# A change to a kernel

A Trainium2 kernel in raw Bass. Each change is traced through the code before it is run; then its result is given, and at the end why.

## The inputs

From the reference program:

~~~python
kernel_name = 'mk_conv_preact_d2_conv_nchw512_r4_0ec2b3'
~~~

The reference program's inputs, by name, type and shape:

~~~text
x: float32 [8, 128, 16, 16]
L0_conv_w_qkv: float32 [384, 128]
L0_conv_w_gate: float32 [4, 128]
L0_conv_b_gate: float32 [4]
L1_conv_W_qkv: float32 [128, 128]
L1_conv_b_qkv: float32 [128]
L1_conv_W_proj: float32 [128, 128]
L1_conv_b_proj: float32 [128]
~~~

## The kernel

This version passes the check below. Parts that the changes do not touch are left out, as marked.

~~~python
from contextlib import ExitStack
import concourse.bass as bass
from concourse import mybir
P = 128
B, H, W = 8, 16, 16
N = H * W
DIL = (1, 2, 4, 8)
ND = len(DIL)
CD = P // ND
HEADS = 2
HD = CD // HEADS
KK = 9
PHASES = 2
SLOTS = B // PHASES
QP = N // 4
QR = H // 4
GC = 4
H1 = 4
HD1 = P // H1
# ... lines 20 to 31 stand in the diff
AX = mybir.AxisListType
W_QKV, W_GATE, W_1, W_1T, W_PT, W_B1, W_BP, W_B1R, W_BG, W_END = 0, 384, 388, 516, 644, 772, 773, 774, 902, 906
C_ID, C_GRP, C_RED, C_BLK, C_DIL, C_END = 0, 128, 256, 384, 512, 516
def columns(d, ci):
    co = (ci - 1) * d
    return max(0, -co), min(W, W - co), co
def pieces(s):
    d = DIL[s]
    if PAD[s]:
        return [(3, 0, 1, 0, 0, 0, d, H)]
    return [(1, 1, 0, 0, 0, 0, 0, H), (2, 0, 2, d, -d, 0, d, H - d)]
def row_offsets(s, j):
# ... lines 44 to 49 stand in the diff
    ro = (ri - 1) * DIL[s]
    return max(0, -ro), min(H, H - ro)
def view(t, offset, dims):
    return bass.AP(t, offset, [[t[:].ap[0][0], P]] + [list(x) for x in dims if x[1] > 1])
def build(nc, x, wpack, consts, selc, out):
    with ExitStack() as ctx:
        def sb(name, shape):
            return ctx.enter_context(nc.sbuf_tensor(name, shape, F32))
        def sem(name):
            return ctx.enter_context(nc.semaphore(name))
        xt = sb("xt", [P, B, N])
        xn = sb("xn", [P, B, N])
        wp = sb("wp", [P, W_END])
        cs = sb("cs", [P, C_END])
        sel = sb("sel", [P, 4, ND, P])
        q = sb("q", [P, ND, PHASES, N])
        k = [sb(f"k{s}", [P, PHASES, ROWS[s], W]) for s in range(ND)]
        v = [sb(f"v{s}", [P, PHASES, ROWS[s], W]) for s in range(ND)]
        qk = [sb(f"qk{s}", [P, KK, N]) for s in range(ND)]
        pv = [sb(f"pv{s}", [P, KK, N]) for s in range(ND)]
        acc = sb("acc", [P, PHASES, ND, N])
        shifted = sb("shifted", [P, KK, QP])
        expd = sb("expd", [P, KK, QP])
        prob = sb("prob", [P, PHASES, KK, QP])
        smax = sb("smax", [P, QP])
        ssum = sb("ssum", [P, QP])
        srec = sb("srec", [P, QP])
        bst = sb("bst", [P, B, 6])
        mv = sb("mv", [P, B, 2])
        msq = sb("msq", [P, B])
        gst = sb("gst", [P, B, 2])
        gsq = sb("gsq", [P, B])
        gvar = sb("gvar", [P, B])
# ... lines 83 to 88 stand in the diff
        gsh = sb("gsh", [P, PHASES, ND])
        gex = sb("gex", [P, PHASES, ND])
        gpick = sb("gpick", [P, PHASES, ND])
        gmax = sb("gmax", [P, PHASES])
        gsum = sb("gsum", [P, PHASES])
        grec = sb("grec", [P, PHASES])
# ... lines 95 to 117 stand in the diff
        sel_zeroed = sem("sel_zeroed")
        sel_loaded = sem("sel_loaded")
        halo_zeroed = sem("halo_zeroed")
        dve_settled = sem("dve_settled")
        mhalf_set = sem("mhalf_set")
        stats_ready = sem("stats_ready")
        gstats_ready = sem("gstats_ready")
        nbias_ready = sem("nbias_ready")
# ... lines 126 to 131 stand in the diff
        gexp_ready = sem("gexp_ready")
        proj_ready = sem("proj_ready")
        proj_copied = sem("proj_copied")
        qk_ready = sem("qk_ready")
        scores_ready = sem("scores_ready")
        shift_ready = sem("shift_ready")
        exp_ready = sem("exp_ready")
        prob_ready = sem("prob_ready")
# ... lines 140 to 145 stand in the diff
        pT_ready = sem("pT_ready")
        pT_copied = sem("pT_copied")
        att_ready = sem("att_ready")
        ashift_ready = sem("ashift_ready")
        aexp_ready = sem("aexp_ready")
        ablk_ready = sem("ablk_ready")
        mT_ready = sem("mT_ready")
        mT_copied = sem("mT_copied")
        mwT_ready = sem("mwT_ready")
        mwT_copied = sem("mwT_copied")
        fin_ready = sem("fin_ready")
# ... lines 157 to 167 stand in the diff
            xv = x.rearrange("b c n -> c b n")
            for i in range(4):
                sp.dma_start(xt[:, 2 * i:2 * i + 2, :], xv[:, 2 * i:2 * i + 2, :]).then_inc(x_loaded[i], 16)
            sp.wait_ge(sel_zeroed, 1)
# ... lines 172 to 180 stand in the diff
            nc.gpsimd.memset(mhalf[:], -0.5).then_inc(mhalf_set, 1)
            nc.gpsimd.memset(sel[:], 0.0).then_inc(sel_zeroed, 1)
            for s in range(ND):
                if PAD[s]:
                    for t in (k[s], v[s]):
                        for r in (0, PAD[s] + H):
                            last = nc.gpsimd.memset(t[:, :, r:r + PAD[s], :], 0.0)
            last.then_inc(halo_zeroed, 1)
            pool.wait_ge(var_ready, 1)
# ... lines 190 to 228 stand in the diff
                    dst = (k, v)[kind - 1][s][:, :, PAD[s]:PAD[s] + H, :]
                    nc.scalar.copy(dst, src.rearrange("p (h r c) -> p h r c", h=PHASES, c=W)).then_inc(proj_copied, 1)
            act.wait_ge(gshift_ready, 1)
            nc.scalar.activation(gex[:], gsh[:], ACT.Exp).then_inc(gexp_ready, 1)
            for ph in range(PHASES):
                act.wait_ge(shift_ready, ph + 1)
# ... lines 235 to 254 stand in the diff
            def link(ins):
                settled[0] += 1
                ins.then_inc(dve_settled, 1)
                dve.wait_ge(dve_settled, settled[0])
            for s, d in enumerate(DIL):
                t = qk[s][:].rearrange("p (a i) (r c) -> p a (i r) c", i=3, c=W)
                nc.vector.memset(t[:, 0, :, 0:d], 0.0)
                last = nc.vector.memset(t[:, 2, :, W - d:W], 0.0)
            link(last)
            for s, d in enumerate(DIL):
                if not PAD[s]:
                    t = qk[s][:].rearrange("p (a i) n -> p a i n", i=3)
# ... lines 267 to 285 stand in the diff
                link(nc.vector.tensor_tensor(gsq[:, bs], gst[:, bs, 0], gst[:, bs, 0], ALU.mult))
                nc.vector.scalar_tensor_tensor(out=gvar[:, bs], in0=gst[:, bs, 1], scalar=EPS, in1=gsq[:, bs],
                                               op0=ALU.add, op1=ALU.subtract).then_inc(var_ready, 1)
            def norm_bias(bs, g):
# ... lines 290 to 302 stand in the diff
                dst = pexp[:, ph, :].rearrange("p (i j h) -> p i j h", j=SLOTS, h=HEADS)
                nc.vector.tensor_copy(dst, view(pooled, ph, [[0, P // (SLOTS * HEADS)], [PHASES, SLOTS], [0, HEADS]])
                                      ).then_inc(pexp_ready, 1)
            def gate_shift():
                dve.wait_ge(glog_ready, 1)
                bg = wp[:, W_BG:W_BG + ND]
                link(nc.vector.tensor_tensor(glog[:], ps[:, ST, 32:32 + PHASES * ND].rearrange("p (h s) -> p h s", s=ND),
                                             view(wp, W_BG, [[0, PHASES], [1, ND]]), ALU.add))
                link(nc.vector.tensor_reduce(gmax[:], glog[:], AX.X, ALU.max))
                nc.vector.tensor_tensor(gsh[:], glog[:], view(gmax, 0, [[1, PHASES], [0, ND]]),
                                        ALU.subtract).then_inc(gshift_ready, 1)
            def gate_pick():
                dve.wait_ge(gexp_ready, 1)
                link(nc.vector.tensor_reduce(gsum[:], gex[:], AX.X, ALU.add))
                link(nc.vector.reciprocal(grec[:], gsum[:]))
# ... lines 318 to 337 stand in the diff
                if ph:
                    dve.wait_ge(exp_ready, ph)
                nc.vector.tensor_tensor(shifted[:], view(ps, 512 * SC, [[QP, KK], [1, QP]]),
                                        view(smax, 0, [[0, KK], [1, QP]]), ALU.subtract).then_inc(shift_ready, 1)
            def softmax_divide(ph):
                dve.wait_ge(exp_ready, ph + 1)
                link(nc.vector.tensor_reduce(ssum[:], view(expd, 0, [[1, QP], [QP, KK]]), AX.X, ALU.add))
                link(nc.vector.reciprocal(srec[:], ssum[:]))
                nc.vector.scalar_tensor_tensor(out=prob[:, ph, :, :], in0=expd[:], scalar=gate[:, ph:ph + 1],
                                               in1=view(srec, 0, [[0, KK], [1, QP]]), op0=ALU.mult, op1=ALU.mult
                                               ).then_inc(prob_ready, 1)
            def multiply_pv(ph, s, part):
                ci = CENTRE_FIRST[part]
                c = 12 * ph + 3 * s + part
                if c == 0:
                    dve.wait_ge(proj_copied, len(tiles))
                dve.wait_ge(spread_ready, c + 1)
                if ph and part == 0:
                    dve.wait_ge(added, ADDS * (s + 1))
                c0, c1, co = columns(DIL[s], ci)
                nc_ = c1 - c0
                for n, ri, dri, r0, dr, a0, da, rows in pieces(s):
                    o = view(pv[s], (3 * ci + ri) * N + r0 * W + c0, [[dri * N + dr * W, n], [W, rows], [1, nc_]])
                    if ci == 1 and n == 1:
                        o = view(acc, (ph * ND + s) * N, [[W, rows], [1, nc_]])
                    a = view(ps, 1024 * (c % 2) + 64 * r0 + W * ri + c0, [[W * dri + 64 * dr, n], [64, rows], [1, nc_]])
# ... lines 364 to 439 stand in the diff
                return nc.tensor.matmul(o, w, m, start=start, stop=stop)
# ... lines 441 to 468 stand in the diff
                    for j in range(4):
                        last = mm(ps[32 * j:32 * j + 32, bank, 0:(b - a) * QP].rearrange("p (o n) -> p o n", n=QP), w,
                                  qk[s][:, a:b, QP * j:QP * j + QP], start=(s == 0), stop=(s == ND - 1))
                last.then_inc(scores_ready, 1)
# ... lines 473 to 478 stand in the diff
                        pe.wait_ge(pv_ready, c - 1)
                    c0, c1, _ = columns(DIL[s], ci)
                    for j in range(4):
                        i0, i1 = row_offsets(s, j)
                        dims = lambda slot, row: [[slot, i1 - i0], [row, QR], [1, c1 - c0]]
                        o = view(ps, 1024 * (c % 2) + 64 * QR * j + W * i0 + c0, dims(W, 64))
# ... lines 485 to 560 stand in the diff
    from concourse.bass_utils import run_bass_kernel_spmd
    def get(name):
        return np.asarray(inputs[name])
    w1, b1 = get("L1_conv_W_qkv"), get("L1_conv_b_qkv")
    wpack = np.concatenate([
        get("L0_conv_w_qkv").T, get("L0_conv_w_gate").T, w1, w1.T, get("L1_conv_W_proj").T, b1[:, None],
        get("L1_conv_b_proj")[:, None], np.broadcast_to(b1, (P, P)), np.broadcast_to(get("L0_conv_b_gate"), (P, ND))],
        axis=1)
    p = np.arange(P)
    score = np.arange(32)
    head_of = 2 * (p // CD) + p % CD // HD
    reduce_ = np.zeros((P, ND, 32), np.float32)
    for s in range(ND):
        reduce_[p, s, 8 * s + head_of] = 1
    consts = np.concatenate([
        np.eye(P, dtype=np.float32), (p[:, None] // GC == p // GC).astype(np.float32) / GC, reduce_.reshape(P, -1),
        (p[:, None] // HD1 == p // HD1).astype(np.float32),
        (p[:, None] % 32 // 8 == np.arange(ND)).astype(np.float32)], axis=1)
    selc = np.zeros((32, ND, P), np.float32)
    for s in range(ND):
        selc[:, s, :] = score[:, None] == 8 * s + head_of
    arrays = {"x_dram": np.ascontiguousarray(get("x").reshape(B, P, N)),
# ... lines 583 to 585 left out
    args = [nc.dram_tensor(n, a.shape, mybir.dt.from_np(a.dtype), kind="ExternalInput").ap() for n, a in arrays.items()]
    out = nc.dram_tensor("out_dram", (B, P, N), F32, kind="ExternalOutput").ap()
    build(nc, *args, out)
    r = run_bass_kernel_spmd(nc, [arrays], core_ids=[0])
    return r.results[0]["out_dram"].reshape(B, P, H, W)
~~~

## The check

Each version is built for the chip and then run in the instruction-level simulator with its race detector on. The run must end, and the outputs must be finite and agree with the reference within bounds. A version can fail by a data race, a semaphore race, a deadlock, NaN or inf, wrong values, a read of memory that it has not written, or a refusal by the build. The simulator fills memory that was never written with NaN and refuses most reads of bytes that still belong to an earlier tile.

## Change 1, to the kernel above

~~~diff
--- before.py
+++ after.py
@@ -20,12 +20,22 @@
 PAD = [d if d < 4 else 0 for d in DIL]
 ROWS = [H + 2 * p for p in PAD]
 EPS = 1e-5
-ADDS = KK - 1
-CENTRE_FIRST = (1, 0, 2)
-SECOND_AFTER = (1, 2, 3, 5, 7, 8, 10)
-SECOND_PE = ((0, 1), (2, 3), (4,), (5, 6))
 SCALE0 = float(HD) ** -0.5
 SCALE1 = float(N) ** -0.5
+CENTRE_FIRST = (1, 0, 2)
+GB = 2
+GROUPS = B // GB
+NORM_ON_ACT = (1, 3, 5)
+def pipelined(steps, first_skip=0):
+    skip = first_skip or [0] * GROUPS
+    order = [(t - g, g) for t in range(steps + GROUPS - 1) for g in range(GROUPS) if 0 <= t - g < steps]
+    return [(s, g) for s, g in order if s >= skip[g]]
+DVE_BETWEEN = {8: ((0, 0),), 9: ((0, 1),), 10: ((1, 0),), 11: ((1, 1), (2, 0))}
+DVE_SECOND = pipelined(7, [3, 2, 0, 0])
+PE_BETWEEN = {2: ((0, 0), (0, 1)), 3: ((1, 0), (1, 1))}
+PE_SECOND = pipelined(7, [2, 2, 0, 0])
+ACT_SECOND = pipelined(4)
+RSQRT_AFTER = ((1, 4), (1, 7))
 F32 = mybir.dt.float32
 ALU = mybir.AluOpType
 ACT = mybir.ActivationFunctionType
@@ -44,6 +54,14 @@
     if PAD[s]:
         return 0, 3
     return (0 if QR * j >= DIL[s] else 1), (3 if QR * j + DIL[s] < H else 2)
+def additions(s):
+    order = [(3 * ci + 1, 3 * ci + ri) for ci, ri in ((1, 0), (0, 0), (1, 2), (0, 2), (2, 0))]
+    order += [(4, 1), (7, 8), (4, 7)]
+    after = [None, None, 0, 1, None, 3, 4, 6]
+    return [(t, a, f) for (t, a), f in zip(order, after)]
+ADDS = len(additions(0))
+ADD_NEEDS = (1, 2, 2, 2, 3, 3, 3, 3)
+POOL_SUMS = (ND, 2)
 def valid_rows(s, ri):
     if PAD[s]:
         return 0, H
@@ -83,6 +101,7 @@
         mhalf = sb("mhalf", [P, B])
         rstd = sb("rstd", [P, B])
         nbias = sb("nbias", [P, B])
+        warm = sb("warm", [P, 1])
         pooled = sb("pooled", [P, B])
         pexp = sb("pexp", [P, PHASES, P])
         glog = sb("glog", [P, PHASES, ND])
@@ -95,23 +114,23 @@
         gsel = sb("gsel", [P, PHASES])
         gate = sb("gate", [P, PHASES])
         x1 = sb("x1", [P, B, N])
-        xn1 = sb("xn1", [P, SLOTS, N])
-        pT = sb("pT", [P, SLOTS, 2, P])
-        amax = sb("amax", [P, SLOTS])
-        ash = sb("ash", [P, SLOTS, HD1])
-        aex = sb("aex", [P, SLOTS, HD1])
-        asum = sb("asum", [P, SLOTS])
-        arec = sb("arec", [P, SLOTS])
-        anorm = sb("anorm", [P, SLOTS, HD1])
-        ablk = sb("ablk", [P, SLOTS, P])
-        mT = sb("mT", [P, SLOTS, P])
-        mwT = sb("mwT", [P, SLOTS, P])
-        obias = sb("obias", [P, SLOTS])
-        ot = sb("ot", [P, B, N])
+        xn1 = sb("xn1", [P, GROUPS, GB, N])
+        pT = sb("pT", [P, GROUPS, GB * 2, P])
+        amax = sb("amax", [P, GROUPS, GB])
+        ash = sb("ash", [P, GROUPS, GB, HD1])
+        aex = sb("aex", [P, GROUPS, GB, HD1])
+        asum = sb("asum", [P, GROUPS, GB])
+        arec = sb("arec", [P, GROUPS, GB])
+        anorm = sb("anorm", [P, GROUPS, GB, HD1])
+        ablk = sb("ablk", [P, GROUPS, GB, P])
+        mT = sb("mT", [P, GROUPS, GB, P])
+        mwT = sb("mwT", [P, GROUPS, GB, P])
+        obias = sb("obias", [P, GROUPS, GB])
         ps = ctx.enter_context(nc.psum_tensor("ps", [P, 8, 512], F32))
         SC = 4
         ST = 7
-        LP, LS = 4, 6
+        PROJ_BANKS = (0, 1, 2, 3, 6)
+        FIRST_BANK, SECOND_BANK = (4, 6, 0, 2), (5, 7, 1, 3)
         x_loaded = [sem(f"x_loaded{i}") for i in range(4)]
         w_loaded = sem("w_loaded")
         c_loaded = sem("c_loaded")
@@ -126,6 +145,7 @@
         var_ready = sem("var_ready")
         rstd_ready = sem("rstd_ready")
         xn_ready = sem("xn_ready")
+        xn_act_ready = sem("xn_act_ready")
         pexp_ready = sem("pexp_ready")
         glog_ready = sem("glog_ready")
         gshift_ready = sem("gshift_ready")
@@ -140,6 +160,7 @@
         spread_ready = sem("spread_ready")
         pv_ready = sem("pv_ready")
         added = sem("added")
+        dve_added = sem("dve_added")
         restored = sem("restored")
         obias_ready = sem("obias_ready")
         xn1_ready = sem("xn1_ready")
@@ -157,11 +178,21 @@
         out_ready = sem("out_ready")
         out_stored = sem("out_stored")
         ident = cs[:, C_ID:C_ID + P]
-        xph = xt[:].rearrange("p (j h) n -> p h j n", h=PHASES)
-        x1ph = x1[:].rearrange("p (j h) n -> p h j n", h=PHASES)
-        mvph = mv[:].rearrange("p (j h) t -> p h j t", h=PHASES)
+        def group(g):
+            first = PHASES * GB * (g % 2) + g // 2
+            return slice(first, first + PHASES * (GB - 1) + 1, PHASES)
+        def batch(g, i):
+            return group(g).start + PHASES * i
         tiles = [(kind, s) for s in range(ND) for kind in (0, 1)] + [(2, s) for s in range(ND)]
-        PROJ_BANKS = 6
+        def operands(ph, s, n, target, slot):
+            ci, ri = divmod(slot, 3)
+            c0, c1, _ = columns(DIL[s], ci)
+            r0, r1 = valid_rows(s, ri)
+            def rect(t):
+                return t.rearrange("p (r c) -> p r c", c=W)[:, r0:r1, c0:c1]
+            o = rect(acc[:, ph, s, :] if target == 4 else pv[s][:, target, :])
+            a = rect(pv[s][:, 4, :]) if n == 0 and PAD[s] else o
+            return o, a, rect(pv[s][:, slot, :])
         block = ctx.enter_context(nc.Block())
         @block.sync
         def _(sp):
@@ -172,9 +203,9 @@
             for j in range(4):
                 sp.dma_start(sel[32 * j:32 * j + 32, j, :, :], selc).then_inc(sel_loaded, 16)
             for n in range(B):
-                b = PHASES * (n % SLOTS) + n // SLOTS
+                b = batch(n // GB, n % GB)
                 sp.wait_ge(out_ready, n + 1)
-                sp.dma_start(out[b], ot[:, b, :]).then_inc(out_stored, 16)
+                sp.dma_start(out[b], x1[:, b, :]).then_inc(out_stored, 16)
             sp.wait_ge(out_stored, 16 * B)
         @block.gpsimd
         def _(pool):
@@ -190,39 +221,39 @@
             pool.wait_ge(mhalf_set, 1)
             nc.gpsimd.tensor_tensor(rstd[:], gvar[:], mhalf[:], ALU.pow).then_inc(rstd_ready, 1)
             def rsqrt(g):
-                bs = slice(g - 1, B, PHASES)
-                pool.wait_ge(var_ready, g + 1)
-                nc.gpsimd.tensor_tensor(rstd[:, bs], gvar[:, bs], mhalf[:, bs], ALU.pow).then_inc(rstd_ready, 1)
-            def add(s, ph, n, slot, first=None):
-                ci, ri = divmod(slot, 3)
-                c0, c1, _ = columns(DIL[s], ci)
-                r0, r1 = valid_rows(s, ri)
-                def rect(t):
-                    return t.rearrange("p (r c) -> p r c", c=W)[:, r0:r1, c0:c1]
-                total = rect(acc[:, ph, s, :])
-                if n:
-                    pool.wait_ge(added, ADDS * (ND * ph + s) + n)
-                src = total if first is None else rect(pv[s][:, first, :])
-                nc.gpsimd.tensor_tensor(total, src, rect(pv[s][:, slot, :]), ALU.add).then_inc(added, 1)
+                pool.wait_ge(var_ready, g + 2)
+                nc.gpsimd.tensor_tensor(rstd[:, group(g)], gvar[:, group(g)], mhalf[:, group(g)],
+                                        ALU.pow).then_inc(rstd_ready, 1)
+            base = 0
             for ph in range(PHASES):
-                for s in range(ND):
-                    if ph == 1 and s == 1:
-                        rsqrt(1)
-                    n = 0
-                    for part, ci in enumerate(CENTRE_FIRST):
-                        pool.wait_ge(pv_ready, 12 * ph + 3 * s + part + 1)
-                        for slot in (3 * ci, 3 * ci + 2) if ci == 1 else (3 * ci, 3 * ci + 1, 3 * ci + 2):
-                            add(s, ph, n, slot, first=4 if n == 0 and PAD[s] else None)
-                            n += 1
-            rsqrt(2)
+                for s in range(POOL_SUMS[ph]):
+                    for n, (target, slot, after) in enumerate(additions(s)):
+                        chunk = 12 * ph + 3 * s + ADD_NEEDS[n]
+                        if n == 0 or ADD_NEEDS[n] > ADD_NEEDS[n - 1]:
+                            pool.wait_ge(pv_ready, chunk)
+                        if after is not None:
+                            pool.wait_ge(added, base + after + 1)
+                        o, a, b = operands(ph, s, n, target, slot)
+                        nc.gpsimd.tensor_tensor(o, a, b, ALU.add).then_inc(added, 1)
+                        if ph == 1 and (s, n) in RSQRT_AFTER:
+                            rsqrt(RSQRT_AFTER.index((s, n)))
+                    base += ADDS
+            for g in range(len(RSQRT_AFTER), GROUPS):
+                rsqrt(g)
         @block.scalar
         def _(act):
             act.dma_start(wp[:], wpack).then_inc(w_loaded, 16)
             act.dma_start(cs[:], consts).then_inc(c_loaded, 16)
+            act.wait_ge(mhalf_set, 1)
+            nc.scalar.activation(warm[:], mhalf[:, 0:1], ACT.Exp)
+            act.wait_ge(nbias_ready, 1)
+            for b in NORM_ON_ACT:
+                nc.scalar.activation(xn[:, b, :], xt[:, b, :], ACT.Identity, bias=nbias[:, b:b + 1],
+                                     scale=rstd[:, b:b + 1]).then_inc(xn_act_ready, 1)
             act.wait_ge(halo_zeroed, 1)
             for n, (kind, s) in enumerate(tiles):
                 act.wait_ge(proj_ready, n + 1)
-                src = ps[:, n % PROJ_BANKS, :]
+                src = ps[:, PROJ_BANKS[n % len(PROJ_BANKS)], :]
                 if kind == 0:
                     nc.scalar.copy(q[:, s, :, :], src.rearrange("p (h n) -> p h n", h=PHASES)).then_inc(proj_copied, 1)
                 else:
@@ -235,20 +266,26 @@
                 if ph:
                     act.wait_ge(prob_ready, ph)
                 nc.scalar.activation(expd[:], shifted[:], ACT.Exp, scale=SCALE0).then_inc(exp_ready, 1)
-            for ph in range(PHASES):
-                act.wait_ge(nbias_ready, ph + 2)
-                if ph:
-                    act.wait_ge(fin_ready, SLOTS * ph)
-                for j in range(SLOTS):
-                    b = PHASES * j + ph
-                    nc.scalar.activation(xn1[:, j, :], x1[:, b, :], ACT.Identity, bias=nbias[:, b:b + 1],
+            def norm(g):
+                act.wait_ge(nbias_ready, g + 2)
+                for i in range(GB):
+                    b = batch(g, i)
+                    nc.scalar.activation(xn1[:, g, i, :], x1[:, b, :], ACT.Identity, bias=nbias[:, b:b + 1],
                                          scale=rstd[:, b:b + 1]).then_inc(xn1_ready, 1)
-                act.wait_ge(ashift_ready, ph + 1)
-                nc.scalar.activation(aex[:], ash[:], ACT.Exp, scale=SCALE1).then_inc(aexp_ready, 1)
-                act.wait_ge(mT_ready, ph + 1)
-                nc.scalar.copy(mT[:], ps[:, LS + 1, :].rearrange("p (j n) -> p j n", j=SLOTS)).then_inc(mT_copied, 1)
-                act.wait_ge(mwT_ready, ph + 1)
-                nc.scalar.copy(mwT[:], ps[:, LP, :].rearrange("p (j n) -> p j n", j=SLOTS)).then_inc(mwT_copied, 1)
+            def attention_exp(g):
+                act.wait_ge(ashift_ready, g + 1)
+                nc.scalar.activation(aex[:, g], ash[:, g], ACT.Exp, scale=SCALE1).then_inc(aexp_ready, 1)
+            def copy_fused(g):
+                act.wait_ge(mT_ready, g + 1)
+                nc.scalar.copy(mT[:, g], ps[:, FIRST_BANK[g], 0:GB * P].rearrange("p (i n) -> p i n", i=GB)
+                               ).then_inc(mT_copied, 1)
+            def copy_fused_projection(g):
+                act.wait_ge(mwT_ready, g + 1)
+                nc.scalar.copy(mwT[:, g], ps[:, SECOND_BANK[g], 0:GB * P].rearrange("p (i n) -> p i n", i=GB)
+                               ).then_inc(mwT_copied, 1)
+            steps = (norm, attention_exp, copy_fused, copy_fused_projection)
+            for step, g in ACT_SECOND:
+                steps[step](g)
         @block.vector
         def _(dve):
             settled = [0]
@@ -267,19 +304,17 @@
                     nc.vector.memset(t[:, :, 0, 0:d * W], 0.0)
                     last = nc.vector.memset(t[:, :, 2, (H - d) * W:N], 0.0)
             link(last)
-            def channel_stats(src, b0s, g):
-                for b in b0s:
-                    if g == 0 and b % 2 == 0:
+            def channel_stats(src, bs):
+                for b in range(B)[bs]:
+                    if src is xt and b % 2 == 0:
                         dve.wait_ge(x_loaded[b // 2], 16)
                     last = nc.vector.bn_stats(bst[:, b, :], src[:, b, :])
                 link(last)
-                for b in b0s:
+                for b in range(B)[bs]:
                     last = nc.vector.bn_aggr(mv[:, b, :], bst[:, b, :])
                 link(last)
-                bs = slice(b0s[0], B, b0s[1] - b0s[0])
                 link(nc.vector.tensor_tensor(msq[:, bs], mv[:, bs, 0], mv[:, bs, 0], ALU.mult))
                 nc.vector.tensor_tensor(mv[:, bs, 1], mv[:, bs, 1], msq[:, bs], ALU.add).then_inc(stats_ready, 1)
-                return bs
             def group_variance(bs, n, bank, g):
                 dve.wait_ge(gstats_ready, g + 1)
                 link(nc.vector.tensor_copy(gst[:, bs, :], ps[:, bank, 0:2 * n].rearrange("p (b t) -> p b t", t=2)))
@@ -290,13 +325,15 @@
                 dve.wait_ge(rstd_ready, g + 1)
                 nc.vector.scalar_tensor_tensor(out=nbias[:, bs], in0=gst[:, bs, 0], scalar=-1.0, in1=rstd[:, bs],
                                                op0=ALU.mult, op1=ALU.mult).then_inc(nbias_ready, 1)
-            every = channel_stats(xt, range(B), 0)
+            every = slice(0, B)
+            channel_stats(xt, every)
             group_variance(every, B, ST, 0)
             norm_bias(every, 0)
             dve.wait_ge(nbias_ready, 1)
             for b in range(B):
-                nc.vector.tensor_scalar(xn[:, b, :], xt[:, b, :], rstd[:, b:b + 1], nbias[:, b:b + 1],
-                                        ALU.mult, ALU.add).then_inc(xn_ready, 1)
+                if b not in NORM_ON_ACT:
+                    nc.vector.tensor_scalar(xn[:, b, :], xt[:, b, :], rstd[:, b:b + 1], nbias[:, b:b + 1],
+                                            ALU.mult, ALU.add).then_inc(xn_ready, 1)
             link(nc.vector.tensor_tensor(pooled[:], mv[:, :, 0], rstd[:], ALU.mult))
             link(nc.vector.tensor_tensor(pooled[:], pooled[:], nbias[:], ALU.add))
             for ph in range(PHASES):
@@ -318,20 +355,19 @@
                 link(nc.vector.tensor_tensor(gpick[:], gex[:], view(cs, C_DIL, [[0, PHASES], [1, ND]]), ALU.mult))
                 link(nc.vector.tensor_reduce(gsel[:], gpick[:], AX.X, ALU.add))
                 link(nc.vector.tensor_tensor(gate[:], gsel[:], grec[:], ALU.mult))
-            def multiply_qk(ph, s):
+            def multiply_qk(ph, s, ci):
                 if ph == 0:
                     dve.wait_ge(proj_copied, 2 * s + 2)
-                else:
+                elif ci == 0:
                     dve.wait_ge(scores_ready, s + 1)
-                for ci in range(3):
-                    c0, c1, co = columns(DIL[s], ci)
-                    nc_ = c1 - c0
-                    for n, ri, dri, r0, dr, a0, da, rows in pieces(s):
-                        o = view(qk[s], (3 * ci + ri) * N + r0 * W + c0, [[dri * N + dr * W, n], [W, rows], [1, nc_]])
-                        a = view(q, (s * PHASES + ph) * N + r0 * W + c0, [[dr * W, n], [W, rows], [1, nc_]])
-                        b = view(k[s], (ph * ROWS[s] + a0) * W + c0 + co, [[da * W, n], [W, rows], [1, nc_]])
-                        last = nc.vector.tensor_tensor(o, a, b, ALU.mult)
-                last.then_inc(qk_ready, 1)
+                c0, c1, co = columns(DIL[s], ci)
+                for n, ri, dri, r0, dr, a0, da, rows in pieces(s):
+                    o = view(qk[s], (3 * ci + ri) * N + r0 * W + c0, [[dri * N + dr * W, n], [W, rows], [1, c1 - c0]])
+                    a = view(q, (s * PHASES + ph) * N + r0 * W + c0, [[dr * W, n], [W, rows], [1, c1 - c0]])
+                    b = view(k[s], (ph * ROWS[s] + a0) * W + c0 + co, [[da * W, n], [W, rows], [1, c1 - c0]])
+                    last = nc.vector.tensor_tensor(o, a, b, ALU.mult)
+                if ci == 2:
+                    last.then_inc(qk_ready, 1)
             def softmax_shift(ph):
                 dve.wait_ge(scores_ready, ND * (ph + 1))
                 link(nc.vector.tensor_reduce(smax[:], view(ps, 512 * SC, [[1, QP], [QP, KK]]), AX.X, ALU.max))
@@ -364,76 +400,83 @@
                     b = view(v[s], (ph * ROWS[s] + a0) * W + c0 + co, [[da * W, n], [W, rows], [1, nc_]])
                     last = nc.vector.tensor_tensor(o, a, b, ALU.mult)
                 last.then_inc(pv_ready, 1)
-            batches = [range(ph, B, PHASES) for ph in range(PHASES)]
-            def first_residual(ph):
-                dve.wait_ge(restored, ph + 1)
-                for half in range(2):
-                    last = nc.vector.tensor_tensor(x1ph[:, ph, 2 * half:2 * half + 2, :],
-                                                   xph[:, ph, 2 * half:2 * half + 2, :],
-                                                   ps[:, LS + half, :].rearrange("p (j n) -> p j n", j=2), ALU.add)
-                link(last)
-                channel_stats(x1, batches[ph], ph + 1)
-            def copy_pT(ph):
-                for half in range(2):
-                    dve.wait_ge(pT_ready, SLOTS * ph + 2 * half + 2)
-                    nc.vector.tensor_tensor(pT[:, 2 * half:2 * half + 2, :, :].rearrange("p j t n -> p (j t) n"),
-                                            ps[:, LP + half, :].rearrange("p (a n) -> p a n", n=P),
-                                            view(wp, W_B1R, [[0, 4], [1, P]]), ALU.add).then_inc(pT_copied, 1)
-            def attention_shift(ph):
-                dve.wait_ge(att_ready, ph + 1)
-                att = ps[:, LS, 0:SLOTS * HD1].rearrange("p (j e) -> p j e", e=HD1)
-                link(nc.vector.tensor_reduce(amax[:], att, AX.X, ALU.max))
-                nc.vector.tensor_tensor(ash[:], att, view(amax, 0, [[1, SLOTS], [0, HD1]]),
+            def add_neighbours(ph, s):
+                done = ADDS * (s - POOL_SUMS[ph])
+                for n, (target, slot, after) in enumerate(additions(s)):
+                    if n == 0 or ADD_NEEDS[n] > ADD_NEEDS[n - 1]:
+                        dve.wait_ge(pv_ready, 12 * ph + 3 * s + ADD_NEEDS[n])
+                    if after is not None:
+                        dve.wait_ge(dve_added, done + after + 1)
+                    o, a, b = operands(ph, s, n, target, slot)
+                    nc.vector.tensor_tensor(o, a, b, ALU.add).then_inc(dve_added, 1)
+            def first_residual(g):
+                dve.wait_ge(restored, g + 1)
+                link(nc.vector.tensor_tensor(x1[:, group(g), :], xt[:, group(g), :],
+                                             ps[:, FIRST_BANK[g], :].rearrange("p (i n) -> p i n", i=GB), ALU.add))
+                channel_stats(x1, group(g))
+            def second_variance(g):
+                group_variance(group(g), GB, SECOND_BANK[g], g + 1)
+            def second_norm_bias(g):
+                norm_bias(group(g), g + 1)
+            def copy_pT(g):
+                dve.wait_ge(pT_ready, g + 1)
+                nc.vector.tensor_tensor(pT[:, g], ps[:, FIRST_BANK[g], :].rearrange("p (a n) -> p a n", n=P),
+                                        view(wp, W_B1R, [[0, 2 * GB], [1, P]]), ALU.add).then_inc(pT_copied, 1)
+            def attention_shift(g):
+                dve.wait_ge(att_ready, g + 1)
+                att = ps[:, SECOND_BANK[g], 0:GB * HD1].rearrange("p (i e) -> p i e", e=HD1)
+                link(nc.vector.tensor_reduce(amax[:, g], att, AX.X, ALU.max))
+                nc.vector.tensor_tensor(ash[:, g], att, view(amax, GB * g, [[1, GB], [0, HD1]]),
                                         ALU.subtract).then_inc(ashift_ready, 1)
-            def attention_divide(ph):
-                dve.wait_ge(aexp_ready, ph + 1)
-                link(nc.vector.tensor_reduce(asum[:], aex[:], AX.X, ALU.add))
-                link(nc.vector.reciprocal(arec[:], asum[:]))
-                link(nc.vector.tensor_tensor(anorm[:], aex[:], view(arec, 0, [[1, SLOTS], [0, HD1]]), ALU.mult))
-                nc.vector.tensor_tensor(ablk[:].rearrange("p j (h e) -> p j h e", h=H1),
-                                        view(anorm, 0, [[HD1, SLOTS], [0, H1], [1, HD1]]),
-                                        view(cs, C_BLK, [[0, SLOTS], [HD1, H1], [1, HD1]]),
+            def attention_divide(g):
+                dve.wait_ge(aexp_ready, g + 1)
+                link(nc.vector.tensor_reduce(asum[:, g], aex[:, g], AX.X, ALU.add))
+                link(nc.vector.reciprocal(arec[:, g], asum[:, g]))
+                link(nc.vector.tensor_tensor(anorm[:, g], aex[:, g], view(arec, GB * g, [[1, GB], [0, HD1]]), ALU.mult))
+                nc.vector.tensor_tensor(ablk[:, g].rearrange("p i (h e) -> p i h e", h=H1),
+                                        view(anorm, GB * HD1 * g, [[HD1, GB], [0, H1], [1, HD1]]),
+                                        view(cs, C_BLK, [[0, GB], [HD1, H1], [1, HD1]]),
                                         ALU.mult).then_inc(ablk_ready, 1)
-            def output_bias(ph):
-                dve.wait_ge(mwT_ready, ph + 1)
-                nc.vector.tensor_scalar(obias[:], ps[:, LP + 1, 0:SLOTS], wp[:, W_BP:W_BP + 1], None,
-                                        ALU.add).then_inc(obias_ready, 1)
-                dve.wait_ge(obias_ready, ph + 1)
-            def second_residual(ph):
-                for j in range(SLOTS):
-                    b = PHASES * j + ph
-                    dve.wait_ge(fin_ready, SLOTS * ph + (j // 2) * 2 + 2)
-                    nc.vector.scalar_tensor_tensor(out=ot[:, b, :], in0=ps[:, LS + j // 2, N * (j % 2):N * (j % 2) + N],
-                                                   scalar=obias[:, j:j + 1], in1=x1[:, b, :], op0=ALU.add,
+            def second_residual(g):
+                dve.wait_ge(mwT_ready, g + 1)
+                link(nc.vector.tensor_scalar(obias[:, g], ps[:, FIRST_BANK[g], GB * P:GB * P + GB],
+                                             wp[:, W_BP:W_BP + 1], None, ALU.add))
+                dve.wait_ge(fin_ready, g + 1)
+                for i in range(GB):
+                    b = batch(g, i)
+                    nc.vector.scalar_tensor_tensor(out=x1[:, b, :], in0=ps[:, SECOND_BANK[g], N * i:N * i + N],
+                                                   scalar=obias[:, g, i:i + 1], in1=x1[:, b, :], op0=ALU.add,
                                                    op1=ALU.add).then_inc(out_ready, 1)
-            def second_block(ph):
-                bs = slice(ph, B, PHASES)
-                return [lambda: first_residual(ph), lambda: group_variance(bs, SLOTS, LP, ph + 1),
-                        lambda: norm_bias(bs, ph + 1), lambda: copy_pT(ph), lambda: attention_shift(ph),
-                        lambda: attention_divide(ph), lambda: output_bias(ph), lambda: second_residual(ph)]
+            steps = (first_residual, second_variance, second_norm_bias, copy_pT, attention_shift, attention_divide,
+                     second_residual)
             for s in range(ND):
-                multiply_qk(0, s)
+                for ci in range(3):
+                    multiply_qk(0, s, ci)
             gate_shift()
-            multiply_qk(1, 0)
+            for ci in range(3):
+                multiply_qk(1, 0, ci)
             gate_pick()
             softmax_shift(0)
-            multiply_qk(1, 1)
+            multiply_qk(1, 1, 0)
             softmax_divide(0)
-            for s in range(ND):
-                for part in range(3):
-                    multiply_pv(0, s, part)
-                if s + 2 < ND:
-                    multiply_qk(1, s + 2)
-                if s == 2:
+            multiply_qk(1, 1, 1)
+            multiply_qk(1, 1, 2)
+            for c in range(12):
+                multiply_pv(0, c // 3, c % 3)
+                if c < 6:
+                    multiply_qk(1, 2 + c // 3, c % 3)
+                if c == 7:
                     softmax_shift(1)
-            softmax_divide(1)
-            second = second_block(0)
+                if c == 9:
+                    softmax_divide(1)
             for c in range(12):
                 multiply_pv(1, c // 3, c % 3)
-                if c in SECOND_AFTER:
-                    second.pop(0)()
-            for step in second + second_block(1):
-                step()
+                if c % 3 == 2 and c // 3 >= POOL_SUMS[1]:
+                    add_neighbours(1, c // 3)
+                for step, g in DVE_BETWEEN.get(c, ()):
+                    steps[step](g)
+            for step, g in DVE_SECOND:
+                steps[step](g)
         @block.tensor
         def _(pe):
             def mm(o, w, m, start=True, stop=True):
@@ -441,28 +484,30 @@
             pe.wait_ge(c_loaded, 16)
             pe.wait_ge(stats_ready, 1)
             mm(ps[:, ST, 0:2 * B], cs[:, C_GRP:C_GRP + P], mv[:].rearrange("p b t -> p (b t)")).then_inc(gstats_ready, 1)
-            pe.wait_ge(w_loaded, 16)
-            pe.wait_ge(xn_ready, B)
-            for n, (kind, s) in enumerate(tiles):
-                if n >= PROJ_BANKS:
-                    pe.wait_ge(proj_copied, n - PROJ_BANKS + 1)
+            def project(n):
+                kind, s = tiles[n]
+                bank = PROJ_BANKS[n % len(PROJ_BANKS)]
+                if n >= len(PROJ_BANKS):
+                    pe.wait_ge(proj_copied, n - len(PROJ_BANKS) + 1)
                 w0 = W_QKV + P * kind + CD * s
                 for j in range(SLOTS):
-                    last = mm(ps[32 * j:32 * j + 32, n % PROJ_BANKS, :], wp[:, w0:w0 + CD],
+                    if n == 0:
+                        done = [b for b in range(2 * j + 2) if b in NORM_ON_ACT]
+                        if done:
+                            pe.wait_ge(xn_act_ready, len(done))
+                        pe.wait_ge(xn_ready, 2 * j + 2 - len(done))
+                    last = mm(ps[32 * j:32 * j + 32, bank, :], wp[:, w0:w0 + CD],
                               xn[:, 2 * j:2 * j + 2, :].rearrange("p h n -> p (h n)"))
                 last.then_inc(proj_ready, 1)
-                if n == 7:
-                    pe.wait_ge(pexp_ready, PHASES)
-                    pe.wait_ge(var_ready, 1)
-                    for ph in range(PHASES):
-                        last = mm(ps[:, ST, 32 + ND * ph:32 + ND * ph + ND], pexp[:, ph, :], wp[:, W_GATE:W_GATE + ND])
-                    last.then_inc(glog_ready, 1)
+            def gate_logits():
+                pe.wait_ge(pexp_ready, PHASES)
+                pe.wait_ge(var_ready, 1)
+                for ph in range(PHASES):
+                    last = mm(ps[:, ST, 32 + ND * ph:32 + ND * ph + ND], pexp[:, ph, :], wp[:, W_GATE:W_GATE + ND])
+                last.then_inc(glog_ready, 1)
             def sum_scores(ph, s):
-                if s == 0:
-                    if ph:
-                        pe.wait_ge(shift_ready, ph)
-                    else:
-                        pe.wait_ge(proj_copied, len(tiles))
+                if s == 0 and ph:
+                    pe.wait_ge(shift_ready, ph)
                 pe.wait_ge(qk_ready, ND * ph + s + 1)
                 w = cs[:, C_RED + 32 * s:C_RED + 32 * s + 32]
                 for a, b, bank in ((0, 8, SC), (8, 9, SC + 1)):
@@ -473,6 +518,7 @@
             def spread(ph, s):
                 if s == 0:
                     pe.wait_ge(prob_ready, ph + 1)
+                    pe.wait_ge(proj_copied, len(tiles))
                 for part, ci in enumerate(CENTRE_FIRST):
                     c = 12 * ph + 3 * s + part
                     if c >= 2:
@@ -485,76 +531,82 @@
                         m = view(prob, (ph * KK + 3 * ci + i0) * QP + c0, dims(QP, W))
                         last = mm(o, sel[:, j, s, :], m)
                     last.then_inc(spread_ready, 1)
-            def restore(ph):
-                pe.wait_ge(added, ADDS * ND * (ph + 1))
-                if ph:
-                    pe.wait_ge(out_ready, SLOTS * ph)
-                for j in range(SLOTS):
+            def restore(g):
+                ph, first = g // 2, GB * (g % 2)
+                if g % 2 == 0:
+                    pe.wait_ge(added, ADDS * sum(POOL_SUMS[:ph + 1]))
+                    if POOL_SUMS[ph] < ND:
+                        pe.wait_ge(dve_added, ADDS * (ND - POOL_SUMS[ph]))
+                if g == 0:
+                    pe.wait_ge(shift_ready, PHASES)
+                if g == 2:
+                    pe.wait_ge(pv_ready, 12 * PHASES)
+                for i in range(GB):
                     for s in range(ND):
-                        last = mm(ps[32 * s:32 * s + 32, LS + j // 2, N * (j % 2):N * (j % 2) + N],
-                                  ident[:, 32 * j:32 * j + 32], acc[:, ph, s, :])
+                        last = mm(ps[32 * s:32 * s + 32, FIRST_BANK[g], N * i:N * i + N],
+                                  ident[:, 32 * (first + i):32 * (first + i) + 32], acc[:, ph, s, :])
                 last.then_inc(restored, 1)
-            def group_stats(ph):
-                pe.wait_ge(stats_ready, ph + 2)
-                if ph:
-                    pe.wait_ge(mwT_copied, ph)
-                else:
-                    pe.wait_ge(shift_ready, PHASES)
-                mm(ps[:, LP, 0:2 * SLOTS].rearrange("p (j t) -> p j t", t=2), cs[:, C_GRP:C_GRP + P],
-                   mvph[:, ph, :, :]).then_inc(gstats_ready, 1)
-            def project_tokens(ph):
-                pe.wait_ge(var_ready, ph + 2)
-                if ph:
-                    pe.wait_ge(obias_ready, ph)
-                for j in range(SLOTS):
-                    pe.wait_ge(xn1_ready, SLOTS * ph + j + 1)
+            def group_stats(g):
+                pe.wait_ge(stats_ready, g + 2)
+                if g == 1:
+                    pe.wait_ge(gexp_ready, 1)
+                mm(ps[:, SECOND_BANK[g], 0:2 * GB].rearrange("p (i t) -> p i t", t=2), cs[:, C_GRP:C_GRP + P],
+                   mv[:, group(g), :]).then_inc(gstats_ready, 1)
+            def project_tokens(g):
+                for i in range(GB):
+                    pe.wait_ge(xn1_ready, GB * g + i + 1)
                     for t in range(2):
-                        last = mm(ps[:, LP + j // 2, 256 * (j % 2) + P * t:256 * (j % 2) + P * t + P],
-                                  xn1[:, j, P * t:P * t + P], wp[:, W_1T:W_1T + P])
-                    last.then_inc(pT_ready, 1)
-            def attention(ph):
-                for j in range(SLOTS):
-                    if j % 2 == 0:
-                        pe.wait_ge(pT_copied, 2 * ph + j // 2 + 1)
+                        last = mm(ps[:, FIRST_BANK[g], N * i + P * t:N * i + P * t + P],
+                                  xn1[:, g, i, P * t:P * t + P], wp[:, W_1T:W_1T + P])
+                last.then_inc(pT_ready, 1)
+            def attention(g):
+                pe.wait_ge(pT_copied, g + 1)
+                for i in range(GB):
                     for t in range(2):
                         for h in range(H1):
-                            last = mm(ps[32 * h:32 * h + 32, LS, HD1 * j:HD1 * j + HD1], pT[:, j, t, HD1 * h:HD1 * h + HD1],
-                                      pT[:, j, t, HD1 * h:HD1 * h + HD1], start=(t == 0), stop=(t == 1))
+                            w = pT[:, g, 2 * i + t, HD1 * h:HD1 * h + HD1]
+                            last = mm(ps[32 * h:32 * h + 32, SECOND_BANK[g], HD1 * i:HD1 * i + HD1], w, w,
+                                      start=(t == 0), stop=(t == 1))
                 last.then_inc(att_ready, 1)
-            def fuse(ph):
-                pe.wait_ge(ablk_ready, ph + 1)
-                for j in range(SLOTS):
-                    last = mm(ps[:, LS + 1, P * j:P * j + P], ablk[:, j, :], wp[:, W_PT:W_PT + P])
+            def fuse(g):
+                pe.wait_ge(ablk_ready, g + 1)
+                for i in range(GB):
+                    last = mm(ps[:, FIRST_BANK[g], P * i:P * i + P], ablk[:, g, i, :], wp[:, W_PT:W_PT + P])
                 last.then_inc(mT_ready, 1)
-            def fuse_projection(ph):
-                pe.wait_ge(mT_copied, ph + 1)
-                for j in range(SLOTS):
-                    mm(ps[:, LP, P * j:P * j + P], wp[:, W_1:W_1 + P], mT[:, j, :])
-                for j in range(SLOTS):
-                    last = mm(ps[:, LP + 1, j:j + 1], mT[:, j, :], wp[:, W_B1:W_B1 + 1])
+            def fuse_projection(g):
+                pe.wait_ge(mT_copied, g + 1)
+                for i in range(GB):
+                    mm(ps[:, SECOND_BANK[g], P * i:P * i + P], wp[:, W_1:W_1 + P], mT[:, g, i, :])
+                for i in range(GB):
+                    last = mm(ps[:, FIRST_BANK[g], GB * P + i:GB * P + i + 1], mT[:, g, i, :], wp[:, W_B1:W_B1 + 1])
                 last.then_inc(mwT_ready, 1)
-            def finish(ph):
-                pe.wait_ge(mwT_copied, ph + 1)
-                for j in range(SLOTS):
-                    mm(ps[:, LS + j // 2, N * (j % 2):N * (j % 2) + N], mwT[:, j, :], xn1[:, j, :]).then_inc(fin_ready, 1)
-            second = [restore, group_stats, project_tokens, attention, fuse, fuse_projection, finish]
+            def finish(g):
+                pe.wait_ge(mwT_copied, g + 1)
+                for i in range(GB):
+                    last = mm(ps[:, SECOND_BANK[g], N * i:N * i + N], mwT[:, g, i, :], xn1[:, g, i, :])
+                last.then_inc(fin_ready, 1)
+            steps = (restore, group_stats, project_tokens, attention, fuse, fuse_projection, finish)
+            for n in range(8):
+                project(n)
+            gate_logits()
             for s in range(ND):
                 sum_scores(0, s)
+                project(8 + s)
+            sum_scores(1, 0)
             pe.wait_ge(sel_loaded, 64)
-            sum_scores(1, 0)
+            spread(0, 0)
             sum_scores(1, 1)
-            spread(0, 0)
             spread(0, 1)
             sum_scores(1, 2)
+            sum_scores(1, 3)
             spread(0, 2)
-            sum_scores(1, 3)
             spread(0, 3)
             for s in range(ND):
                 spread(1, s)
-                for step in SECOND_PE[s]:
-                    second[step](0)
-            for step in second:
-                step(1)
+                for step, g in PE_BETWEEN.get(s, ()):
+                    steps[step](g)
+            for step, g in PE_SECOND:
+                steps[step](g)
 def kernel(**inputs):
     import numpy as np
     import concourse.bacc as bacc
~~~

### Trace

1. The diff, in order.
- Constants: `GB = 2`, `GROUPS = 4`, `pipelined`, the DVE/PE/ACT schedules, `additions`, `ADD_NEEDS`, `POOL_SUMS = (4, 2)`.
- Buffers: `ot` goes; second-block buffers gain a group axis; `warm` is new. Banks: `PROJ_BANKS = (0,1,2,3,6)`, `FIRST_BANK`, `SECOND_BANK`.
- Semaphores: `xn_act_ready` and `dve_added` are new. Helpers: `group`, `batch`, `operands`.
- Sync: output comes from `x1`. Pool: add tree and `rsqrt`. Scalar: warm-up, three normalisations, grouped steps.
- Vector: `xn` on five batches, `multiply_qk` by `ci`, `add_neighbours`, grouped steps.
- Tensor: `project(n)`, `gate_logits`, grouped steps; two waits at the head of the projections are removed.

2. Group indices. `group(g)` gives batches {0,2}, {4,6}, {1,3}, {5,7}. The slice stop is `first + 3`, so it yields two entries. `restore(3)` has `ph = 1, first = 2`, giving identity columns 64 and 96, that is slots 2 and 3, batches 5 and 7. The store loop uses `batch(n // 2, n % 2)`, and `second_residual` runs at t = 6 + g, so `out_ready` rises in that order. The indices agree.

3. Schedules. `DVE_BETWEEN` runs steps 0, 1, 2 of group 0 and 0, 1 of group 1, matching skips [3, 2, 0, 0]. `PE_BETWEEN` runs steps 0, 1 of groups 0 and 1, matching [2, 2, 0, 0]. No step is lost or repeated.

4. Could the vector and tensor queues wait on each other? At c = 8, `first_residual(0)` needs `restored` 1, issued after spread(1,2); its last chunk, 20, needs `pv_ready` 19, reached at c = 6. At c = 10, `second_variance(0)` needs `gstats_ready` 2, after spread(1,3); chunk 23 needs `pv_ready` 22, met at c = 9. At c = 11, `norm_bias` needs `rstd_ready` 2 from Pool, which needs `var_ready` 2, raised at c = 10. In the tail, project_tokens(0) needs that bias, then restore(2) needs `added` 48 and `dve_added` 16, all raised by c = 11. No cycle there. In phase 0, sum_scores(1,3) precedes spread(0,2), and `multiply_qk(1, 3, 2)` runs at c = 5, before c = 6 needs that spread. That order also progresses.

5. The add tree gives (4,3), (1,0), (4,5), (1,2), (7,6), (4,1), (7,8), (4,7). Does (4,1) see (1,2) finished? Its wait is `base + 4`, covering entries 0 to 3. The last waits `base + 7`. `ADD_NEEDS` 1, 2, 2, 2, 3 fits the centre, left, right order. Unpadded s = 2 writes its centre to `acc`, and `operands` takes `a = o` there. Phase 1 overwrites `pv[s]` only after `added >= 8 * (s + 1)`. The tree holds.

6. PSUM. The groups own banks {4,5}, {6,7}, {0,1}, {2,3}. Bank 4 is freed by `shift_ready` 2; bank 6 by the `proj_copied` 12 wait in `spread`; bank 7 by `gexp_ready`, after `glog` was read; banks 0 to 3 by `pv_ready` 24. Inside a group, `project_tokens` follows the linked residual through `xn1_ready`; `attention` follows `pT_copied`; `fuse` follows `ablk_ready`; `fuse_projection` follows `mT_copied`. The scalar copy of `mwT` and the vector `obias` read use different banks. In `attention` slot i = 0 finishes both t matmuls before i = 1 starts, so cleared bits do no harm. These reuses are ordered.

7. The split normalisation. Vector writes batches 0, 2, 4, 6, 7; scalar writes 1, 3, 5. At j = 0 the tensor engine waits `xn_act_ready` 1 and `xn_ready` 1 (batches 1, 0); at j = 1, 2 and 2; at j = 2, 3 and 3; at j = 3, 3 and 5. Each pair is present before its matmul. `warm` reads `mhalf` after `mhalf_set`, and nothing reads `warm`. In `second_residual`, `x1` is overwritten in place; the scalar read of it is ordered through `xn1_ready`, the finish matmul and `fin_ready`.

8. The removed waits. The old tensor queue had `pe.wait_ge(w_loaded, 16)` and `pe.wait_ge(xn_ready, B)`. Step 7 replaces the second. What replaces the first? `project(0)` reads `wp[:, w0:w0 + CD]` at columns 0 to 31, written by `act.dma_start(wp[:], wpack).then_inc(w_loaded, 16)`. The waits ahead of it are `c_loaded`, `stats_ready`, `xn_act_ready` and `xn_ready`; none counts `w_loaded`.

9. Could another engine have passed the order on? Scalar issues the transfer, but issuing is not finishing, and it never waits on `w_loaded`. The vector statistics depend on `x_loaded`, `gstats_ready` and `rstd_ready`; its first use of `wp`, in `gate_shift`, waits `glog_ready`, itself after the first eight projections. Pool and sync never wait on `w_loaded` either. The printed lines plus diff cover all engine bodies, so the semaphore is raised and never waited on.

10. Does `c_loaded` stand in, since the `cs` transfer follows `wp` on the same scalar queue? The Trainium skill's DMA page says the same engine or queue does not order two DMAs, and that completion is not FIFO per issuing engine; the dependable order is the transfer's own completion semaphore. The same page does say a semaphore write lands after earlier writes of its SDMA engine, and both transfers have 128 partitions, so hardware may finish `wp` first in practice. That is an accident of the two shapes, not an edge the program's semaphores state. The access stays unordered: a DMA write of `wp` against matmul reads of it.

11. Weighing. The schedule, banks and sums closed. The one open place is the projection weights read with no wait on `w_loaded`. In time the load probably ends before the statistics do, so values could come out right; the race detector judges by order rather than timing. The forecast is a data race on `wp` at the first projection matmul, with doubt only over whether the later `c_loaded` is credited with ordering it.

Verdict before the run: it fails with a data race (chance of passing: 12 in 100).

### Result

The version deadlocked.

~~~text
DeadlockException: Deadlock detected!
simulate(): machine quiescent with 66 timeline(s) still parked — deadlock:
  core 0 I-1009: parked on SemWait { wait: SyncWait { sync_type: semaphore, id: 135, ant_name: Some("xn1_ready"), wait_mode: sem_ge_imm, wait_value: Some(3), wait_reg: None }, receive_overhead_ns: 29 }
  core 0 I-194: parked on SemWait { wait: SyncWait { sync_type: semaphore, id: 114, ant_name: Some("var_ready"), wait_mode: sem_ge_imm, wait_value: Some(4), wait_reg: None }, receive_overhead_ns: 35 }
[cut]
~~~

## Trying a fix

In the cut message, `xn1_ready` 3 is `project_tokens(1)`; `var_ready` 4 is `rsqrt(2)`. `pipelined` makes a ring: vector `second_variance(2)` needs `gstats_ready` 4, behind `project_tokens(1)`; that needs `norm(1)`, which `ACT_SECOND` queues behind `attention_exp(0)`; that needs `attention_shift(0)`, behind `second_variance(2)`. Two like rings follow: `second_variance(3)`, `group_stats(3)` behind `fuse(0)`, `attention_divide(0)`; and `second_residual(0)`, `finish(0)` behind `fuse(1)`, `attention_divide(1)`. Every queue must follow one common order. Idle slots give it: scalar after `norm`, tensor before `fuse`, vector before `second_residual`. Reordering one engine would leave a ring. Separately, step 8's missing `w_loaded` wait is restored before the projections.

~~~diff
--- before.py
+++ after.py
@@ -27,13 +27,14 @@
 GROUPS = B // GB
 NORM_ON_ACT = (1, 3, 5)
-def pipelined(steps, first_skip=0):
+def pipelined(steps, idle, first_skip=0):
     skip = first_skip or [0] * GROUPS
-    order = [(t - g, g) for t in range(steps + GROUPS - 1) for g in range(GROUPS) if 0 <= t - g < steps]
+    slots = [s for s in range(steps + 1) if s != idle]
+    order = [(slots.index(t - g), g) for t in range(steps + GROUPS) for g in range(GROUPS) if t - g in slots]
     return [(s, g) for s, g in order if s >= skip[g]]
 DVE_BETWEEN = {8: ((0, 0),), 9: ((0, 1),), 10: ((1, 0),), 11: ((1, 1), (2, 0))}
-DVE_SECOND = pipelined(7, [3, 2, 0, 0])
+DVE_SECOND = pipelined(7, 6, [3, 2, 0, 0])
 PE_BETWEEN = {2: ((0, 0), (0, 1)), 3: ((1, 0), (1, 1))}
-PE_SECOND = pipelined(7, [2, 2, 0, 0])
-ACT_SECOND = pipelined(4)
+PE_SECOND = pipelined(7, 4, [2, 2, 0, 0])
+ACT_SECOND = pipelined(4, 1)
 RSQRT_AFTER = ((1, 4), (1, 7))
 F32 = mybir.dt.float32
@@ -587,4 +588,5 @@
                 last.then_inc(fin_ready, 1)
             steps = (restore, group_stats, project_tokens, attention, fuse, fuse_projection, finish)
+            pe.wait_ge(w_loaded, 16)
             for n in range(8):
                 project(n)
~~~

Slots become 0 to 7 for tensor and vector work and 2, 4, 5, 6 for scalar work; sorted by slot plus group, then group, every producer precedes its consumer, so no ring remains. The skips touch only unchanged early slots, and every semaphore still rises in group order. Buffers and banks stay separate per group. The remaining risk is a data race or wrong value that the deadlock hid, most likely in the regrouped PSUM reuse or the add tree. Chance of passing: 85 in 100.

The patched version passed the check.

The run confirms that the patched version completes and agrees with the reference; it was not run on a chip. The idle slots cure the rings and keep the grouping, but `second_residual(0)` now queues behind `attention_divide(1)`. "Two like rings follow" is short of the full list: among others, `second_residual(1)` needs `finish(1)`, behind `fuse(2)`, which needs `attention_divide(2)`, behind `second_residual(1)`, and the same holds one group later. "Reordering one engine would leave a ring" is false: it is enough to change the tensor queue alone, with `group_stats(2)` and `restore(3)` ahead of `project_tokens(1)`, `group_stats(3)` ahead of `fuse(0)`, and `finish(0)`, `finish(1)` and `finish(2)` each ahead of the next group's `fuse`.

## Why change 1 failed

The rule that decides the case comes from the code: waits in fixed per-engine orders must leave an order that all queues can share. Before the change each engine's list finished one phase of the second block before the next, which gave that order. A chip would hang too; the Trainium skill's page on debugging hangs lists unsatisfiable semaphore waits as a cause.

The trace in hindsight. Step 4 went wrong. It traced only the start of the tail, `project_tokens(0)` and `restore(2)`, and said of it "No cycle there"; step 11 carried this on by calling the places other than `w_loaded` closed. Step 3 checked that no step was lost, not the order, and the order of `ACT_SECOND = pipelined(4)` was not written out. Writing t = 1 of the scalar list and t = 3 to t = 6 of the vector and tensor lists, with the wait of each step beside it, would have shown the three rings that the try names.

The only fault the trace named, the missing `w_loaded` wait of steps 8 to 10, was the forecast. The failing run reported a deadlock instead, and the patched version holds the wait. Step 10 dismissed its own evidence: by the Trainium skill's DMA page, a 128-partition copy uses all 16 engines, and each increment lands after earlier writes of its engine. `c_loaded` at 16 then implies the earlier `wp` data. The page still gives a transfer's own completion semaphore as the ordering that a kernel author has. "The access stays unordered" was too strong.

To carry over. When a change interleaves groups across several in-order engine queues, write out each queue's order in full and follow every wait to its producer's place in the other queue. Checking that each step occurs once does not exclude a cycle.
